# A change to a kernel

A Trainium2 kernel in raw Bass. Each change is traced through the code before it is run; then its result is given, and at the end why.

## The inputs

From the reference program:

~~~python
kernel_name = 'mk_hybrid_d2_jaxref_r8_b90b2f'
~~~

The reference program's inputs, by name, type and shape:

~~~text
L0_attn_a_x: float32 [8, 256, 128]
L0_attn_a_w_aq: float32 [128, 8, 128]
L0_attn_a_w_ak: float32 [128, 8, 128]
L0_attn_a_w_av: float32 [128, 8, 128]
L0_attn_a_w_ao: float32 [8, 128, 128]
L0_attn_b_Wq: float32 [128, 128]
L0_attn_b_bq: float32 [128]
L0_attn_b_Wk: float32 [128, 128]
L0_attn_b_bk: float32 [128]
L0_attn_b_Wv: float32 [128, 128]
L0_attn_b_bv: float32 [128]
L0_attn_b_Wp: float32 [128, 128]
L0_attn_b_bp: float32 [128]
L0_attn_b_Wo: float32 [128, 128]
L0_attn_b_bo: float32 [128]
L0_attn_b_u: float32 [1, 16, 1, 8]
L0_attn_b_v: float32 [1, 16, 1, 8]
L0_ffn_Wr: float32 [128, 8]
L0_ffn_br: float32 [8]
L0_ffn_W_up: float32 [4, 128, 341]
L0_ffn_b_up: float32 [4, 341]
L0_ffn_W_down: float32 [8, 341, 128]
L0_ffn_b_down: float32 [8, 128]
L1_attn_a_Wq: float32 [128, 128]
L1_attn_a_Wk: float32 [128, 128]
L1_attn_a_Wv: float32 [128, 128]
L1_attn_a_Wo: float32 [128, 128]
L1_attn_a_bo: float32 [128]
L1_attn_b_qkv_w: float32 [384, 128]
L1_attn_b_temperature: float32 [16, 1, 1]
L1_attn_b_proj_w: float32 [128, 128]
L1_attn_b_proj_b: float32 [128]
L1_ffn_gate_w: float32 [16, 128]
L1_ffn_expert_bias: float32 [16]
L1_ffn_w1: float32 [16, 128, 128]
L1_ffn_w2: float32 [16, 128, 128]
L1_ffn_w3: float32 [16, 128, 128]
L1_ffn_sw1: float32 [128, 128]
L1_ffn_sw2: float32 [128, 128]
L1_ffn_sw3: float32 [128, 128]
~~~

## The kernel

This version passes the check below. Parts that the changes do not touch are left out, as marked.

~~~python
from contextlib import ExitStack
import numpy as np
import concourse.bass as bass
from concourse import mybir
P = 128
BATCH, SEQ, DM = 8, 256, 128
TILES = BATCH * SEQ // P
PER = SEQ // P
EPS = 1e-5
BIG = 1e30
ALU = mybir.AluOpType
ACT = mybir.ActivationFunctionType
AX = mybir.AxisListType
# ... lines 14 to 26 left out
def linker(engine, sem, start, passed=None):
# ... lines 28 to 35 left out
def wait_if(engine, sem, value):
    if not isinstance(value, int) or value > 0:
        engine.wait_ge(sem, value)
# ... lines 39 to 45 left out
    for it in range(PER):
        nc.vector.bn_stats(B["stats"][:, it, :], tile_of(X, PER * b + it)).then_inc(S["stats"], 1)
    wait_apart(dve, S["stats"], PER * b + PER, S["dve_passed"])
    for it in range(PER):
# ... lines 50 to 54 left out
    for it in range(PER):
        nc.vector.tensor_scalar(B["xn"][:, it, :], tile_of(X, PER * b + it), B["mv"][:, it, 0:1], B["rstd"][:, it:it + 1],
                                ALU.subtract, ALU.mult).then_inc(S["xn"], 1)
# ... lines 58 to 63 left out
CHUNK = 512
# ... lines 65 to 71 left out
def dve_layernorm_all(nc, dve, S, B, X, after=nothing):
# ... lines 73 to 79 left out
    def standardise(c):
        dve.wait_ge(S["rstd"], c + 1)
        for n in range(c * CT, (c + 1) * CT):
            xn = nc.vector.tensor_scalar(B["xn"][:, n, :], X[:, n, :], B["mv"][:, n, 0:1], B["rstd"][:, n:n + 1],
# ... lines 84 to 99 left out
def pe_router(nc, pe, S, B, ident, turned, zT, router_w, logits, loads, after=nothing):
# ... lines 101 to 113 left out
            mm = nc.tensor.transpose(turned[c % len(turned)][:, t, :], B["xn"][:, c * CT + t, :], ident[:])
# ... lines 115 to 118 left out
def act_router(nc, act, S, turned, zT, after=nothing):
# ... lines 120 to 126 left out
DEPTH = 4
# ... lines 128 to 130 left out
ALLK = sum(KEYS)
# ... lines 132 to 139 left out
def wide_attention(nc, stage, X, ident, weights, loaded, x_rest_loaded, sp_beside, pool_beside, pool_last):
    with ExitStack() as ctx:
        def sb(name, shape, dt=F32):
            return ctx.enter_context(nc.sbuf_tensor(f"{stage}_{name}", shape, dt))
        def ps(name, shape, dt=F32):
            return ctx.enter_context(nc.psum_tensor(f"{stage}_{name}", shape, dt))
        B = layernorm_buffers(sb)
        wq, wk, wv, wo, rot, mask = (weights[name] for name in ("wq", "wk", "wv", "wo", "rot", "mask"))
        xT = [sb(f"xT{i}", [P, SEQ]) for i in range(2)]
# ... lines 149 to 154 left out
        nmax = sb("nmax", [P, DEPTH, PER])
# ... lines 156 to 159 left out
        pT = sb("pT", [P, DEPTH, ALLK])
# ... lines 161 to 166 left out
        ps_o = ps("ps_o", [P, 512])
        S = semaphores(nc, stage, LN_SEMS + """mhalf v_mm v qk_mm swapped by_cos by_sin qk scores sneg0 sneg1
            exp total inv probn p_tr pT o oT r x""")
        def pe_transpose_x(pe, b):
            wait_if(pe, S["xn"], PER * b + PER)
            wait_if(pe, S["xT"], b)
            wait_if(pe, S["x"], PER * (b - 2))
            for it in range(PER):
                mm = nc.tensor.transpose(ps_x[:, it * P:(it + 1) * P], B["xn"][:, it, :], ident[:])
            mm.then_inc(S["xn_T"], 1)
        def act_xT(act, b, par):
            wait_if(act, S["xn_T"], b + 1)
            wait_if(act, S["qk_mm"], WH * (b - 1))
            wait_if(act, S["v_mm"], 4 * (b - 1))
            nc.scalar.copy(xT[par][:], ps_x[:, 0:SEQ]).then_inc(S["xT"], 1)
# ... lines 182 to 202 left out
            nc.tensor.matmul(ps_qk[h % 2][:, 1, :], wk[:, h, :], xT[par][:], start=True, stop=True).then_inc(S["qk_mm"], 1)
# ... lines 204 to 274 left out
        def pe_values(pe, b, par, h):
            n, d = WH * b + h, h % DEPTH
            wait_if(pe, S["pT"], n + 1)
            wait_if(pe, S["oT"], n)
            if h == 0:
                wait_if(pe, S["v"], 4 * b + 4)
            nc.tensor.matmul(ps_o[:, 0:SEQ], v[par][:, 0, h * WD:(h + 1) * WD], pT[:, d, 0:SEQ], start=True, stop=False)
            nc.tensor.matmul(ps_o[:, P:SEQ], v[par][:, 1, h * WD:(h + 1) * WD], pT[:, d, SEQ:ALLK], start=False,
                             stop=True).then_inc(S["o"], 1)
        def act_oT(act, b, par, h):
            n = WH * b + h
            wait_if(act, S["o"], n + 1)
            if h == 0:
                wait_if(act, S["r"], PER * (b - 1))
            nc.scalar.copy(oT[par][:, h, :], ps_o[:, 0:SEQ]).then_inc(S["oT"], 1)
# ... lines 290 to 304 left out
        def has(b):
            return not isinstance(b, int) or 0 <= b < BATCH
# ... lines 307 to 395 left out
HEADS, HD = 16, 8
SLOT = 64
PAIRS = HEADS // 2
QUAD = 4
QUADS = HEADS // QUAD
GROUPS = HEADS // 2 * PER
KROWS = 6 * HD
COLS = 32
def group(n):
    quad, t, s = n // 4, n // 2 % 2, n % 2
# ... lines 406 to 416 left out
def narrow_weights(nc, ctx, stage, args):
    def sb(name, width, rows=P):
        return ctx.enter_context(nc.sbuf_tensor(f"{stage}_{name}", [rows, width], F32))
# ... lines 420 to 433 left out
def narrow_attention(nc, stage, kind, X, ident, ident_bf, constants, weights, args):
    rel, causal, l2 = kind == "rel", kind == "causal", kind == "l2"
    exp_scale = 1.0 if l2 else float(1.0 / np.sqrt(np.float32(HD)))
    with ExitStack() as ctx:
        def sb(name, shape, dt=F32):
            return ctx.enter_context(nc.sbuf_tensor(f"{stage}_{name}", shape, dt))
        def ps(name, shape, dt=F32):
            return ctx.enter_context(nc.psum_tensor(f"{stage}_{name}", shape, dt))
        B = layernorm_buffers(sb) | {"mhalf": constants["mhalf"]}
        wqkv, wo, bo = (weights[name] for name in ("wqkv", "wo", "bo"))
        q3, k3, v1, ones = (constants[name] for name in ("q3", "k3", "v1", "ones"))
        qkv = sb("qkv", [P, TILES, 3 * DM])
        xT = sb("xT", [P, SEQ])
# ... lines 447 to 450 left out
        nmax = sb("nmax", [P, PER, HEADS])
        pT = sb("pT", [P, PER, HEADS, SEQ])
# ... lines 453 to 457 left out
        ps_o = ps("ps_o", [P, 2, SEQ])
        ps_t = [ps(f"ps_t{i}", [P, 512]) for i in range(2)]
        ps_n = [ps(f"ps_n{i}", [P, 2, SEQ]) for i in range(2)]
# ... lines 461 to 463 left out
        S = semaphores(nc, stage, LN_SEMS + """sp_passed act_passed qkv_mm qkv
            q3 k3 q_hi k_hi v1 q_tr k_tr qT_a qT_b kT_a kT_b scores nmax pv oU turned rinv o o_tr oT r x dve_stack pool_stack""")
        if not rel:
            nrest = sb("nrest", [P, PER, HEADS])
            m3 = constants["m3"]
            mT = sb("mT", [P, SEQ], BF16)
# ... lines 470 to 502 left out
        def slots(t3, it, first, n, step=1):
# ... lines 504 to 560 left out
        def pe_transpose_x(pe, b):
            wait_if(pe, S["xn"], PER * b + PER)
            if rel:
                wait_if(pe, S["x"], PER * (b - 3))
                wait_if(pe, S["o"], 2 * (b - 3) + 1)
            else:
                wait_if(pe, S["x"], PER * (b - 2))
            for it in range(PER):
                mm = nc.tensor.transpose(ps_x[:, it * P:(it + 1) * P], B["xn"][:, it, :], ident[:])
            mm.then_inc(S["xn_T"], 1)
# ... lines 571 to 582 left out
        def act_xT(act, b):
            wait_if(act, S["xn_T"], b + 1)
            wait_if(act, S["qkv_mm"], PER * b)
            nc.scalar.copy(xT[:], ps_x[:, 0:SEQ]).then_inc(S["xT"], 1)
        def act_qkv(act, b):
            for it in range(PER):
                wait_if(act, S["qkv_mm"], PER * b + it + 1)
                nc.scalar.copy(tile_of(qkv, PER * b + it), ps_t[it][:, 0:3 * DM]).then_inc(S["qkv"], 1)
# ... lines 591 to 615 left out
        def dve_sources(dve, b):
# ... lines 617 to 622 left out
            if l2:
# ... lines 624 to 629 left out
                for it in range(PER):
# ... lines 631 to 633 left out
                    nc.vector.tensor_tensor(heads_of(qk[:, it, 0:DM]), heads_of(sq[:, it, 0:DM]),
                                            tinv[:, :, None].to_broadcast([P, HEADS, HD]), ALU.mult).then_inc(S["scaled"], 1)
                wait_if(dve, S["scaled"], PER * b + PER)
        def act_stack(act, b, *tiles):
            for it in tiles or range(PER):
                sources_ready(act, b, it, True)
                wait_apart(act, S["q_tr"], 2 * b, S["act_passed"])
                nc.scalar.copy(slots(q3, it, 0, 3), rep(q_source(b, it), 3)).then_inc(S["q_hi"], 1)
                wait_apart(act, S["k_tr"], 2 * b, S["act_passed"])
                nc.scalar.copy(slots(k3, it, 0, 2, 3), rep(k_source(b, it), 2))
                nc.scalar.copy(slots(k3, it, 5, 1), rep(k_source(b, it), 1)).then_inc(S["k_hi"], 1)
        def split_q(dve, link, t3, rest, q, it, hi, count, done):
            wait_if(dve, hi, count)
# ... lines 647 to 679 left out
        def pe_transpose_q(pe, b, projected, groups_done=0):
            wait_if(pe, S["q3"], PER * b + PER)
            for h, e in enumerate("ab"):
                wait_if(pe, S["qkv"], PER * projected)
                if rel:
                    wait_if(pe, S["pT"], groups_done)
                pe_transpose(q3, h, S["q_tr"])
        def pe_transpose_k(pe, b, groups_done=0):
            wait_if(pe, S["k3"], PER * b + PER)
            for h, e in enumerate("ab"):
                wait_if(pe, S["qT_" + e], b + 1)
                if rel:
                    wait_if(pe, S["pT"], groups_done)
# ... lines 693 to 700 left out
        def pe_scores(pe, b, par, n):
            quad, it, s, hs = group(n)
            if n == 0:
                for name in ("qT_a", "qT_b", "kT_a", "kT_b"):
                    wait_if(pe, S[name], b + 1)
                if not rel:
                    wait_if(pe, S["mT"], b)
            wait_if(pe, S["nmax"], GROUPS * b + n - 1)
            keys = P * (it + 1) if causal else SEQ
# ... lines 710 to 716 left out
        def dve_max(dve, b, n):
            quad, it, s, hs = group(n)
            wait_if(dve, S["scores"], GROUPS * b + n + 1)
            keys = P * (it + 1) if causal else SEQ
            nc.vector.tensor_reduce(pair_of(nmax[:, it, :], quad, s), ps_n[s][:, :, 0:keys], AX.X, ALU.max,
                                    negate=True).then_inc(S["nmax"], 1)
        def dve_negmax(dve, b):
# ... lines 724 to 728 left out
            wait_if(dve, S["nmax"], GROUPS * b + GROUPS)
# ... lines 730 to 740 left out
        def act_mT(act, b):
            wait_if(act, S["m_tr"], b + 1)
            wait_if(act, S["scoresT"], GROUPS * b)
            nc.scalar.copy(mT[:], ps_m).then_inc(S["mT"], 1)
        def pe_scoresT(pe, b, par, n):
            quad, jt, s, hs = group(n)
# ... lines 747 to 750 left out
            q0 = P * jt if causal else 0
# ... lines 752 to 759 left out
        def act_exp(act, b, n):
            quad, jt, s, hs = group(n)
            q0 = P * jt if causal else 0
            wait_if(act, S["scoresT"], GROUPS * b + n + 1)
            wait_if(act, S["pv"], QUADS * (b - 1) + quad + 1)
            nc.scalar.activation(pair_of(pT[:, jt, :, q0:SEQ], quad, s), ps_w[s][:, :, q0:SEQ], ACT.Exp,
                                 scale=exp_scale).then_inc(S["expd"], 1)
        def act_v1(act, b):
            wait_if(act, S["qkv"], PER * b + PER)
            wait_apart(act, S["pv"], QUADS * b, S["act_passed"])
            for it in range(PER):
                copied = nc.scalar.copy(v1[:, it, :, 0:HD], heads_of(tile_of(qkv, PER * b + it)[:, 2 * DM:3 * DM]))
            copied.then_inc(S["v1"], 1)
        def pe_values(pe, b, quad):
            wait_if(pe, S["pT" if rel else "expd"], GROUPS * b + 4 * quad + 4)
            if quad == 0:
                wait_if(pe, S["v1"], b + 1)
            if quad % 2 == 0:
                wait_if(pe, S["oU"], 2 * b + quad // 2)
            for jt in range(PER):
                q0 = P * jt if causal else 0
                for j in range(QUAD):
                    h = QUAD * quad + j
                    mm = nc.tensor.matmul(ps_o[COLS * j:COLS * (j + 1), quad % 2, q0:SEQ], v1[:, jt, h, :], pT[:, jt, h, q0:SEQ],
                                          start=jt == 0, stop=jt == PER - 1)
            mm.then_inc(S["pv"], 1)
        def act_oU(act, b, half):
            wait_if(act, S["pv"], QUADS * b + 2 * half + 2)
            wait_if(act, S["turned"], 2 * (b - 1) + half + 1)
            nc.scalar.copy(oU[:, half, :, :], ps_o[:]).then_inc(S["oU"], 1)
        def pe_turn_back(pe, b, half, projected):
            wait_if(pe, S["oU"], 2 * b + half + 1)
            wait_if(pe, S["x"], PER * b)
            wait_if(pe, S["xT"], projected)
# ... lines 794 to 814 left out
        def act_oT(act, b):
            wait_if(act, S["o_tr"], b + 1)
            wait_if(act, S["r"], PER * b)
            nc.scalar.copy(oT[:], ps_x[:, 0:SEQ]).then_inc(S["oT"], 1)
# ... lines 819 to 835 left out
        def act_stack_v(act, b):
            for it in range(PER):
                wait_if(act, S["qv"], PER * b + it + 1)
                wait_if(act, S["qv_tr"], 2 * b)
                nc.scalar.copy(slots(qv3, it, 0, 3), rep(qv[:, it, :], 3)).then_inc(S["qv_hi"], 1)
# ... lines 841 to 844 left out
        def pe_transpose_v(pe, b, groups_done):
            wait_if(pe, S["qv3"], PER * b + PER)
            wait_if(pe, S["pT"], groups_done)
# ... lines 848 to 865 left out
        def act_psb(act, b, n):
# ... lines 867 to 870 left out
            nc.scalar.copy(psb[:, k, s:QUAD:2, 1:SEQ + 1], ps_w[s][:]).then_inc(S["psb"], 1)
        def dve_add_max(dve, b, n):
# ... lines 873 to 879 left out
            taken.then_inc(S["nmax"], 1)
        def act_prob(act, b, n):
            quad, it, s, hs = group(n)
            wait_if(act, S["nmax"], GROUPS * b + n + 1)
# ... lines 884 to 888 left out
        def pe_transpose_p(pe, b, n, before, turn):
# ... lines 890 to 894 left out
            wait_if(pe, S["pT"], GROUPS * b + n - 1)
# ... lines 896 to 900 left out
        def dve_pT(dve, b, n):
            quad, it, s, hs = group(n)
            wait_if(dve, S["p_tr"], GROUPS * b + n + 1)
            wait_if(dve, S["pv"], QUAD * (b - 1) + quad + 1)
            dst = pT[:, :, QUAD * quad + s:QUAD * quad + s + 3:2, it * P:(it + 1) * P].rearrange("p j r i -> p r j i")
            nc.vector.tensor_copy(dst, ps_t[n % 2][:].rearrange("p (r j i) -> p r j i", r=2, j=PER)).then_inc(S["pT"], 1)
# ... lines 907 to 913 left out
        def sp_read(sp, b, quad):
# ... lines 915 to 917 left out
            if not isinstance(b, int) or b > 0:
                wait_apart(sp, S["nmax"], GROUPS * (b - 1) + 4 * quad + 4, S["sp_passed"])
# ... lines 920 to 925 left out
        def has(b):
            return not isinstance(b, int) or 0 <= b < BATCH
# ... lines 928 to 1127 left out
        def program(eng, turn):
# ... lines 1129 to 1133 left out
            for b in range(BATCH - 2, BATCH + 1):
# ... lines 1135 to 1152 left out
        clear_semaphores(nc, S)
SLOTS = 6
ROWS = SLOTS * HD
SUMS = 3
# ... lines 1157 to 1162 stand in the diff
def paired_attention(nc, stage, kind, X, ident, ident_bf, constants, weights, masks=None):
    causal, l2 = kind == "causal", kind == "l2"
    exp_scale = 1.0 if l2 else float(1.0 / np.sqrt(np.float32(HD)))
    with ExitStack() as ctx:
        def sb(name, shape, dt=F32):
            return ctx.enter_context(nc.sbuf_tensor(f"{stage}_{name}", shape, dt))
        def ps(name):
            return ctx.enter_context(nc.psum_tensor(f"{stage}_{name}", [P, 512], F32))
        B = layernorm_buffers(sb) | {"mhalf": constants["mhalf"]}
# ... lines 1172 to 1175 left out
        wqk = sb("wqk", [P, 2, DM])
        xT = sb("xT", [P, XRING, SEQ])
        hi = sb("hi", [P, 2, SEQ], BF16)
        rest = sb("rest", [P, 2, SEQ])
        mid = sb("mid", [P, 2, SEQ], BF16)
        lo = sb("lo", [P, 2, SEQ], BF16)
        nmax = sb("nmax", [P, 2, PER, HEADS])
        mrest = sb("mrest", [P, PER, HEADS])
        m3 = sb("m3", [P, PER, SUMS * HEADS], BF16)
        mT = sb("mT", [P, SEQ], BF16)
        v1 = sb("v1", [P, 2, PER, HEADS, COLS])
        pT = sb("pT", [P, PER, HEADS, SEQ])
        oU = sb("oU", [P, 2, SEQ])
# ... lines 1189 to 1197 stand in the diff
            stacked0 stacked1 stacked2 stacked3 scores nmax msplit m3 m_tr mT m_written m_in0 m_in1
            scoresT expd v_mm v1 pv oU turned rinv o o_tr oT r x set wqk kset""")
        if causal:
            steps, tri = masks["steps"], masks["tri"]
            S |= semaphores(nc, stage, "kept")
        if l2:
            temp = weights["temperature"]
            tinv = sb("tinv", [P, HEADS])
# ... lines 1206 to 1209 left out
            factor = sb("factor", [P, 2 * PER, HEADS])
            qkn = sb("qkn", [P, 2 * PER, DM])
            S |= semaphores(nc, stage, "square floor rn factor qkn qk_tr temp")
        def bank(t):
            return t[:].rearrange("p (a i) -> p a i", a=2)
        def has(b):
            return 0 <= b < BATCH
        def upto(b):
            return min(max(b, 0), BATCH)
        def rows(s, n):
            return slice(SLOT * s, SLOT * s + n)
        def pair_columns(t, quad, s):
            first = s * SIDE + 2 * quad
            return t[:, first:first + 2]
        def keys_of(it):
            return P * (it + 1) if causal else SEQ
        def of_quads(t, sub, part):
            first = 2 * HD * sub + HD * part
# ... lines 1228 to 1253 stand in the diff
            for a in range(2):
                for it in range(PER):
                    mm = nc.tensor.transpose(bank(ps_b)[:, a, it * P:(it + 1) * P], qkn[:, 2 * it + a, :], ident[:])
# ... lines 1257 to 1273 stand in the diff
            h, q0 = hs[r], first_query(jt)
            mm = nc.tensor.matmul(bank(ps_w[s])[:, r, q0:SEQ], kT[rows(s, WROWS), b % RING, h // 2, jt * P:(jt + 1) * P],
                                  qT[rows(s, WROWS), b % RING, h // 2, q0:SEQ], start=True, stop=True)
            if r == 1:
                mm.then_inc(S["scoresT"], 1)
        def pe_scores(pe, b, n, r):
# ... lines 1280 to 1286 stand in the diff
                nc.tensor.matmul(out[:, keys - P:keys], steps[rows(s, SLOT), SLOT:SLOT + P], tri[rows(s, SLOT), :], start=False,
                                 stop=False)
                mm = nc.tensor.matmul(out[:, keys - SLOT:keys], steps[rows(s, SLOT), 0:P], tri[rows(s, SLOT), 0:SLOT],
                                      start=False, stop=True)
            if r == 1:
                mm.then_inc(S["scores"], 1)
        def pe_step(pe, t, n):
            if has(t):
                if n == 0:
                    pe.wait_ge(S[f"m_in{t % 2}"], 32 * (t // 2 + 1))
                wait_if(pe, S["expd"], GROUPS * t + n - 1)
# ... lines 1298 to 1304 stand in the diff
                if has(t):
# ... lines 1306 to 1327 stand in the diff
                    mm = nc.tensor.transpose(ps_c[:, c * P:(c + 1) * P], oU[:, half, it * P:(it + 1) * P], ident[:])
            mm.then_inc(S["turned"], 1)
        def pe_transpose_o(pe, b):
            wait_if(pe, S["o"], 2 * b + 2)
            for it in range(PER):
                mm = nc.tensor.transpose(ps_c[:, it * P:(it + 1) * P], o[:, it, :], ident[:])
            mm.then_inc(S["o_tr"], 1)
        def pe_output(pe, b):
            wait_if(pe, S["oT"], b + 1)
            for it in range(PER):
                out = ps_c[:, SEQ + it * P:SEQ + (it + 1) * P]
                nc.tensor.matmul(out, oT[:, it * P:(it + 1) * P], wo[:], start=True, stop=False)
                mm = nc.tensor.matmul(out, ones[:], bo[:], start=False, stop=True)
            mm.then_inc(S["r"], 1)
        def pe_turn(pe, t):
# ... lines 1343 to 1380 stand in the diff
            wait_if(act, S["v_mm"], b + 1)
# ... lines 1382 to 1388 stand in the diff
            copied.then_inc(S["v1"], 1)
# ... lines 1390 to 1396 stand in the diff
            wait_if(act, S["scoresT"], GROUPS * b + n + 1)
            wait_if(act, S["pv"], QUADS * (b - 1) + quad + 1)
            nc.scalar.activation(pair_of(pT[:, jt, :, q0:SEQ], quad, s), bank(ps_w[s])[:, :, q0:SEQ], ACT.Exp,
                                 scale=exp_scale).then_inc(S["expd"], 1)
        def act_oU(act, b):
            wait_if(act, S["pv"], QUADS * b + QUADS)
            wait_if(act, S["turned"], b)
            nc.scalar.copy(oU[:], bank(ps_o)).then_inc(S["oU"], 1)
        def act_oT(act, b):
            wait_if(act, S["o_tr"], b + 1)
            wait_if(act, S["r"], b)
            nc.scalar.copy(oT[:], ps_c[:, 0:SEQ]).then_inc(S["oT"], 1)
        def act_turn(act, t):
# ... lines 1410 to 1431 stand in the diff
            dve.wait_ge(S["stats"], PER * b + PER)
            for it in range(PER):
                nc.vector.bn_aggr(B["mv"][:, it, :], B["stats"][:, it, :]).then_inc(S["var"], 1)
        def dve_standardise_of(dve, b):
            dve.wait_ge(S["rstd"], b + 1)
            wait_if(dve, S["xn_T"], b)
            for it in range(PER):
                nc.vector.tensor_scalar(B["xn"][:, it, :], X[:, PER * b + it, :], B["mv"][:, it, 0:1], B["rstd"][:, it:it + 1],
                                        ALU.subtract, ALU.mult).then_inc(S["xn"], 1)
        def dve_scale(dve, b):
            dve.wait_ge(S["factor"], 2 * b + 2)
            wait_if(dve, S["qk_tr"], b)
            by = factor[:, :, None, :].to_broadcast([P, 2 * PER, HD, HEADS])
            nc.vector.tensor_tensor(qkn[:].rearrange("p a (e h) -> p a e h", e=HD),
                                    ps_b[:].rearrange("p (a e h) -> p a e h", a=2 * PER, e=HD), by, ALU.mult
                                    ).then_inc(S["qkn"], 1)
        def dve_rest(dve, b):
            dve.wait_ge(S["hi"], b + 1)
            wait_if(dve, S["lo"], b)
            nc.vector.tensor_tensor(rest[:], bank(ps_b), hi[:], ALU.subtract).then_inc(S["rest"], 1)
        def dve_max(dve, b, n):
            quad, it, _, _ = group(n)
            s = 1 - n % 2
# ... lines 1455 to 1461 stand in the diff
            turned = ps_c[:].rearrange("p (g c) -> p g c", c=2 * HD)
            nc.vector.reciprocal(rinv[:], turned[:, :, HD]).then_inc(S["rinv"], 1)
            dve.wait_ge(S["rinv"], b + 1)
            wait_if(dve, S["o_tr"], b)
            for sub in range(2):
                def part(t):
                    return t.rearrange("p g (s j e) -> p g s j e", s=2, j=QUAD)[:, :, sub]
                by = rinv[:].rearrange("p (g j s) -> p g j s", j=QUAD, s=2)[:, :, :, sub]
                nc.vector.tensor_tensor(part(o[:].rearrange("p i (a c) -> p (i a) c", a=2)),
                                        turned.rearrange("p (g j s) c -> p g j s c", j=QUAD, s=2)[:, :, :, sub, 0:HD],
                                        by[:, :, :, None].to_broadcast([P, 2 * PER, QUAD, HD]), ALU.mult).then_inc(S["o"], 1)
        def dve_residual(dve, b):
            dve.wait_ge(S["r"], b + 1)
            x = X[:, PER * b:PER * b + PER, :]
            nc.vector.tensor_tensor(x, ps_c[:, SEQ:].rearrange("p (i c) -> p i c", i=PER), x, ALU.add).then_inc(S["x"], 1)
        def dve_turn(dve, t):
# ... lines 1478 to 1497 stand in the diff
            pool.wait_ge(S["vareps"], b + 1)
            nc.gpsimd.tensor_tensor(B["rstd"][:], B["veps"][:], B["mhalf"][:], ALU.pow).then_inc(S["rstd"], 1)
        def pool_norm(pool, b):
# ... lines 1501 to 1511 left out
            nc.gpsimd.tensor_tensor(to[:, :, 0, :], of[:, :, 0:1].to_broadcast([P, PER, HEADS]),
                                    tinv[:, None, :].to_broadcast([P, PER, HEADS]), ALU.mult).then_inc(S["factor"], 1)
            nc.gpsimd.tensor_copy(to[:, :, 1, :], of[:, :, 1:2].to_broadcast([P, PER, HEADS])).then_inc(S["factor"], 1)
        def pool_split(pool, b):
            pool.wait_ge(S["rest"], b + 1)
            wait_if(pool, S["written"], 96 * b)
            nc.gpsimd.tensor_copy(mid[:], rest[:]).then_inc(S["mid"], 1)
            pool.wait_ge(S["mid"], b + 1)
            nc.gpsimd.tensor_tensor(lo[:], rest[:], mid[:], ALU.subtract).then_inc(S["lo"], 1)
        def pool_maxima(pool, b):
            link = linker(pool, S["msplit"], 4 * b)
            part = [m3[:, :, k * HEADS:(k + 1) * HEADS] for k in range(SUMS)]
            pool.wait_ge(S["nmax"], GROUPS * b + GROUPS)
            wait_if(pool, S["m_tr"], b)
            link(nc.gpsimd.tensor_copy(part[0], nmax[:, b % 2]))
            link(nc.gpsimd.tensor_tensor(mrest[:], nmax[:, b % 2], part[0], ALU.subtract))
            link(nc.gpsimd.tensor_copy(part[1], mrest[:]))
            link(nc.gpsimd.tensor_tensor(mrest[:], mrest[:], part[1], ALU.subtract))
            nc.gpsimd.tensor_copy(part[2], mrest[:]).then_inc(S["m3"], 1)
        def pool_keep(pool, b, n):
            quad, jt, s, hs = group(n)
            diagonal = pair_of(pT[:, jt, :, jt * P:(jt + 1) * P], quad, s)
# ... lines 1534 to 1536 left out
        def pool_set_v1(pool):
            nc.gpsimd.memset(v1[:], 0.0).then_inc(S["set"], 1)
            pool.wait_ge(S["set"], 1)
            of = v1[:].rearrange("p u i h c -> p (u i) h c")
            for k in range(2 * PER):
                for sub in range(2):
                    nc.gpsimd.memset(of_quads(of[:, k], sub, 1), 1.0).then_inc(S["set"], 1)
        def pool_turn(pool, t):
            if has(t + 1):
                pool_maxima(pool, t + 1)
# ... lines 1547 to 1560 stand in the diff
            sp.wait_ge(S["m_written"], 16 * b + 16)
            of = maxima[b].rearrange("(k s r) i -> s k r i", s=2, r=SIDE)
            for s in range(2):
                sp.dma_start(qT[SLOT * s + ROWS:SLOT * s + WROWS, b % RING], of[s]).then_inc(S[f"m_in{b % 2}"], 16)
        def sp_stacks(sp, b):
            for name, part, signal in (("hi", hi, "hi"), ("mid", mid, "mid"), ("lo", lo, "lo")):
# ... lines 1567 to 1575 left out
                for s in range(2):
                    sp.dma_start(to[rows(s, ROWS), b % RING], of[s]).then_inc(S[f"stacked{b % RING}"], 16)
        def sp_turn(sp, t):
            if has(t + 1):
# ... lines 1580 to 1586 stand in the diff
                for t in TURNS:
                    pe_turn(pe, t)
            @block.scalar
            def _(act):
                for a in range(2):
                    nc.scalar.copy(wqk[:, a, :].rearrange("p (e s r) -> p r s e", s=2, r=SIDE),
                                   wqkv[:, a * DM:(a + 1) * DM].rearrange("p (r s e) -> p r s e", s=2, e=HD)
                                   ).then_inc(S["wqk"], 1)
                for t in TURNS:
                    act_turn(act, t)
            @block.vector
            def _(dve):
                if l2:
# ... lines 1600 to 1603 left out
                for t in TURNS:
                    dve_turn(dve, t)
            @block.gpsimd
            def _(pool):
                for t in TURNS:
                    pool_turn(pool, t)
            @block.sync
            def _(sp):
                for s in range(2):
                    to = kT[SLOT * s + ROWS:SLOT * s + WROWS].rearrange("p a b i -> p (a b) i")
                    sp.dma_start(to, constants["ones_bf"][:, None, :].to_broadcast([SUMS, RING * SIDE, SEQ])).then_inc(S["kset"], 16)
# ... lines 1615 to 1618 left out
def token_choice_ffn(nc, stage, X, ident, args, out=None):
    E, ALL = EXPERTS1, EXPERTS1 + 1
    with ExitStack() as ctx:
        def sb(name, shape, dt=F32):
            return ctx.enter_context(nc.sbuf_tensor(f"{stage}_{name}", shape, dt))
        def ps(name, shape, dt=F32):
            return ctx.enter_context(nc.psum_tensor(f"{stage}_{name}", shape, dt))
        B = all_layernorm_buffers(sb)
# ... lines 1627 to 1646 left out
        ps_a = [ps(f"ps_a{i}", [P, CHUNK]) for i in range(2)]
        ps_b = [ps(f"ps_b{i}", [P, CHUNK]) for i in range(2)]
        ps_y = [ps(f"ps_y{i}", [P, CT, P]) for i in range(2)]
        turned = [ps("turned", [P, CT, P])]
        S = semaphores(nc, stage, ALL_LN_SEMS + """cleared loaded logits step exps gates weights0 weights1
            up silu gated down x out_stored""")
# ... lines 1653 to 1684 left out
        def act_logits(act):
            act.wait_ge(S["router"], CHUNKS)
            nc.scalar.copy(logits[:], ps_l[:]).then_inc(S["logits"], 1)
# ... lines 1688 to 1690 left out
        def pe_up(pe, e, k, c):
# ... lines 1692 to 1696 left out
            nc.tensor.matmul(ps_a[c % 2][:], w[:, k, 0, :], zT[:, tok], start=True, stop=True).then_inc(S["up"], 1)
            nc.tensor.matmul(ps_b[c % 2][:], w[:, k, 1, :], zT[:, tok], start=True, stop=True).then_inc(S["up"], 1)
# ... lines 1699 to 1714 left out
        def act_silu(act, e, c):
# ... lines 1716 to 1718 left out
            nc.scalar.activation(act_h[:, c % 2, :], ps_a[c % 2][:], ACT.Silu).then_inc(S["silu"], 1)
# ... lines 1720 to 1725 left out
        def dve_gated(dve, e, k, c):
# ... lines 1727 to 1730 left out
            nc.vector.tensor_tensor(hT[:, c % 2, :], ps_b[c % 2][:], act_h[:, c % 2, :], ALU.mult).then_inc(S["gated"], 1)
# ... lines 1732 to 1837 left out
def expert_choice_ffn(nc, stage, X, ident, reloaded, args):
    E = EXPERTS0
    with ExitStack() as ctx:
        def sb(name, shape, dt=F32):
            return ctx.enter_context(nc.sbuf_tensor(f"{stage}_{name}", shape, dt))
        def ps(name, shape, dt=F32):
            return ctx.enter_context(nc.psum_tensor(f"{stage}_{name}", shape, dt))
        B = all_layernorm_buffers(sb)
# ... lines 1846 to 1849 left out
        earlier = sb("earlier", [P, P])
# ... lines 1851 to 1884 left out
        rest = sb("rest", [P, TILES, E])
# ... lines 1886 to 1903 left out
        S = semaphores(nc, stage, ALL_LN_SEMS + """cleared loaded weights stored step exps shifted_logits probs V
            counted summed bits hot picked sums tokens xg_T xgT up mid down
            weighed y added """ + " ".join(f"gather{i}" for i in range(GATHERS)))
# ... lines 1907 to 1911 left out
        with nc.Block() as block:
            @block.sync
            def _(sp):
# ... lines 1915 to 1928 left out
                for c in range(CHUNKS):
                    sp.wait_ge(S["xn"], c + 1)
                    dst = z_d[c * CHUNK:(c + 1) * CHUNK, :].rearrange("(n p) c -> p n c", p=P)
                    sp.dma_start(dst, B["xn"][:, c * CT:(c + 1) * CT, :]).then_inc(S["stored"], 16)
# ... lines 1933 to 1947 left out
            def _(pe):
                pe_router(nc, pe, S, B, ident, ps_x, zT, wr, ps_lt, SMALL)
                pe.wait_ge(S["probs"], 1)
                nc.tensor.transpose(ps_xa[:, 0:P], flat(prob), ident[:]).then_inc(S["V"], 1)
# ... lines 1952 to 1960 left out
                nc.tensor.transpose(ps_xa[:, P:2 * P], slot[:], ident[:]).then_inc(S["V"], 1)
# ... lines 1962 to 2048 left out
        def dve_tokens(dve, e):
# ... lines 2050 to 2055 left out
            nc.vector.tensor_reduce(weight[:, e, :], sums[:, :, 2:5], AX.X, ALU.add).then_inc(S["tokens"], 1)
# ... lines 2057 to 2174 left out
def network(nc, A, out):
    with ExitStack() as ctx:
        X = ctx.enter_context(nc.sbuf_tensor("X", [P, TILES, DM], F32))
        ident = ctx.enter_context(nc.sbuf_tensor("ident", [P, P], F32))
        ident_bf = ctx.enter_context(nc.sbuf_tensor("ident_bf", [P, P], BF16))
# ... lines 2180 to 2268 left out
    half = WD // 2
# ... lines 2270 to 2281 left out
    earlier = (same * (r[:, None] < r[None, :])).astype(np.float32)
# ... lines 2283 to 2319 left out
~~~

## The check

Each version is built for the chip and then run in the instruction-level simulator with its race detector on. The run must end, and the outputs must be finite and agree with the reference within bounds. A version can fail by a data race, a semaphore race, a deadlock, NaN or inf, wrong values, a read of memory that it has not written, or a refusal by the build. The simulator fills memory that was never written with NaN and refuses most reads of bytes that still belong to an earlier tile.

## Change 1, to the kernel above

~~~diff
--- before.py
+++ after.py
@@ -1157,6 +1157,7 @@
 WROWS = ROWS + SUMS
 RING = 4
 XRING = 6
+NBANKS = 3
 SIDE = HEADS // 2
 Q_SLOTS = {"hi": slice(0, 3), "mid": slice(3, 5), "lo": slice(5, 6)}
 K_SLOTS = {"hi": slice(1, 6, 2), "mid": slice(0, 5, 4), "lo": slice(2, 3)}
@@ -1189,9 +1190,9 @@
         rinv = sb("rinv", [P, 2 * HEADS])
         o = sb("o", [P, PER, DM])
         oT = sb("oT", [P, SEQ])
-        ps_n = [ps(f"ps_n{i}") for i in range(2)]
+        ps_n = [ps(f"ps_n{i}") for i in range(NBANKS)]
         ps_w = [ps(f"ps_w{i}") for i in range(2)]
-        ps_o, ps_a, ps_b, ps_c = ps("ps_o"), ps("ps_a"), ps("ps_b"), ps("ps_c")
+        ps_o, ps_b, ps_c = ps("ps_o"), ps("ps_b"), ps("ps_c")
         stacks = nc.dram_tensor(f"{stage}_stacks", [BATCH, 2, SLOTS, P, SEQ], BF16)
         maxima = nc.dram_tensor(f"{stage}_maxima", [BATCH, SUMS * HEADS, SEQ], BF16)
         S = semaphores(nc, stage, """dve_passed pool_passed stats var vareps rstd xn xn_T xT qk_mm hi rest mid lo written
@@ -1228,26 +1229,24 @@
             return t.rearrange("p (q j) c -> p q j c", j=QUAD)[:, sub::2, :, first:first + HD]
         def first_query(jt):
             return P * jt if causal else 0
+        def scores_bank(b, n):
+            return bank(ps_n[(GROUPS * b + n) % NBANKS])
         def pe_transpose_x(pe, b):
             wait_if(pe, S["xn"], PER * b + PER)
-            wait_if(pe, S["mT"], upto(b - 2))
-            wait_if(pe, S["v1"], upto(b - 3))
-            for it in range(PER):
-                mm = nc.tensor.transpose(ps_a[:, it * P:(it + 1) * P], B["xn"][:, it, :], ident[:])
+            wait_if(pe, S["rest"], b)
+            for it in range(PER):
+                mm = nc.tensor.transpose(ps_b[:, it * P:(it + 1) * P], B["xn"][:, it, :], ident[:])
             mm.then_inc(S["xn_T"], 1)
-        def pe_project_qk(pe, b):
+        def pe_project_qk(pe, b, i):
             wait_if(pe, S["xT"], b + 1)
-            wait_if(pe, S["rest"], b)
-            wait_if(pe, S["hi"], b)
             if b == 0:
                 pe.wait_ge(S["wqk"], 2)
             x = xT[:, b % XRING, :]
-            for i in range(2):
-                if l2:
-                    mm = nc.tensor.matmul(bank(ps_b)[:, i, :], x[:, i * P:(i + 1) * P], wqk[:].rearrange("p a c -> p (a c)"),
-                                          start=True, stop=True)
-                else:
-                    mm = nc.tensor.matmul(bank(ps_b)[:, i, :], wqk[:, i, :], x, start=True, stop=True)
+            if l2:
+                mm = nc.tensor.matmul(bank(ps_b)[:, i, :], x[:, i * P:(i + 1) * P], wqk[:].rearrange("p a c -> p (a c)"),
+                                      start=True, stop=True)
+            else:
+                mm = nc.tensor.matmul(bank(ps_b)[:, i, :], wqk[:, i, :], x, start=True, stop=True)
             mm.then_inc(S["qk_mm"], 1)
         def pe_transpose_qk(pe, b):
             wait_if(pe, S["qkn"], b + 1)
@@ -1257,17 +1256,16 @@
             mm.then_inc(S["qk_tr"], 1)
         def pe_project_v(pe, b):
             wait_if(pe, S["xT"], upto(b + 4))
-            wait_if(pe, S["mT"], b + 1)
-            for it in range(PER):
-                mm = nc.tensor.matmul(ps_a[:, SEQ + it * P:SEQ + (it + 1) * P], xT[:, b % XRING, it * P:(it + 1) * P],
+            wait_if(pe, S["x"], b - 1)
+            for it in range(PER):
+                mm = nc.tensor.matmul(ps_c[:, SEQ + it * P:SEQ + (it + 1) * P], xT[:, b % XRING, it * P:(it + 1) * P],
                                       wqkv[:, 2 * DM:3 * DM], start=True, stop=True)
             mm.then_inc(S["v_mm"], 1)
         def pe_transpose_m(pe, b):
             wait_if(pe, S["m3"], b + 1)
-            wait_if(pe, S["xT"], upto(b + 3))
             wait_if(pe, S["v1"], b)
             for it in range(PER):
-                mm = nc.tensor.transpose(ps_a[:].bitcast(BF16)[0:SUMS * HEADS, it * P:(it + 1) * P], m3[:, it, :], ident_bf[:])
+                mm = nc.tensor.transpose(ps_c[:].bitcast(BF16)[0:SUMS * HEADS, it * P:(it + 1) * P], m3[:, it, :], ident_bf[:])
             mm.then_inc(S["m_tr"], 1)
         def pe_scoresT(pe, b, n, r):
             quad, jt, s, hs = group(n)
@@ -1280,7 +1278,7 @@
             quad, it, _, _ = group(n)
             s = 1 - n % 2
             h, keys = QUAD * quad + s + 2 * r, keys_of(it)
-            out = bank(ps_n[s])[:, r, 0:keys]
+            out = scores_bank(b, n)[:, r, 0:keys]
             mm = nc.tensor.matmul(out, qT[rows(s, ROWS), b % RING, h // 2, it * P:(it + 1) * P],
                                   kT[rows(s, ROWS), b % RING, h // 2, 0:keys], start=True, stop=not causal)
             if causal:
@@ -1298,7 +1296,7 @@
             if has(t + 2):
                 if n == 0:
                     pe.wait_ge(S[f"stacked{(t + 2) % RING}"], 64 * ((t + 2) // RING + 1))
-                wait_if(pe, S["nmax"], GROUPS * (t + 2) + n - 1)
+                wait_if(pe, S["nmax"], GROUPS * (t + 2) + n + 1 - NBANKS)
             if t == 0 and n == 0:
                 pe.wait_ge(S["kset"], 32)
             for r in range(2):
@@ -1306,22 +1304,21 @@
                     pe_scoresT(pe, t, n, r)
                 if has(t + 2):
                     pe_scores(pe, t + 2, n, r)
-        def pe_values(pe, b, quad):
-            half, sub = quad // 2, quad % 2
+        def pe_values(pe, b, quad, jt):
+            half, sub, q0 = quad // 2, quad % 2, first_query(jt)
             wait_if(pe, S["kept" if causal else "expd"], GROUPS * b + 4 * quad + 4)
             if quad == 0:
                 wait_if(pe, S["v1"], b + 1)
                 wait_if(pe, S["oU"], b)
-            for jt in range(PER):
-                q0 = first_query(jt)
-                for j in range(QUAD):
-                    h = QUAD * quad + j
-                    mm = nc.tensor.matmul(bank(ps_o)[COLS * j:COLS * (j + 1), half, q0:SEQ], v1[:, b % 2, jt, h, :],
-                                          pT[:, jt, h, q0:SEQ], start=jt == 0 and sub == 0, stop=jt == PER - 1 and sub == 1)
-            mm.then_inc(S["pv"], 1)
+            for j in range(QUAD):
+                h = QUAD * quad + j
+                mm = nc.tensor.matmul(bank(ps_o)[COLS * j:COLS * (j + 1), half, q0:SEQ], v1[:, b % 2, jt, h, :],
+                                      pT[:, jt, h, q0:SEQ], start=jt == 0 and sub == 0, stop=jt == PER - 1 and sub == 1)
+            if jt == PER - 1:
+                mm.then_inc(S["pv"], 1)
         def pe_turn_back(pe, b):
             wait_if(pe, S["oU"], b + 1)
-            wait_if(pe, S["x"], b)
+            wait_if(pe, S["mT"], upto(b + 2))
             for it in range(PER):
                 for half in range(2):
                     c = 2 * it + half
@@ -1343,38 +1340,41 @@
             for n in range(GROUPS):
                 if has(t) or has(t + 2):
                     pe_step(pe, t, n)
-                if has(t - 1) and n == 2:
-                    pe_values(pe, t - 1, QUADS - 1)
+                if has(t + 4) and n == 0:
+                    pe_transpose_x(pe, t + 4)
+                if has(t - 1) and n in (2, 3):
+                    pe_values(pe, t - 1, QUADS - 1, n - 2)
                 if has(t + 1) and n == 3:
                     pe_transpose_m(pe, t + 1)
-                if has(t + 4) and n == 4:
-                    pe_transpose_x(pe, t + 4)
+                if has(t + 4) and n in (3, 4):
+                    pe_project_qk(pe, t + 4, n - 3)
                 if has(t - 1) and n == 5:
                     pe_turn_back(pe, t - 1)
-                if has(t) and n in (6, 10, 14):
-                    pe_values(pe, t, (n - 6) // 4)
-                if has(t + 4) and n == 7:
-                    pe_project_qk(pe, t + 4)
+                if has(t) and n >= 6 and n % 4 >= 2:
+                    pe_values(pe, t, (n - 6) // 4, n % 4 - 2)
                 if has(t - 1) and n == 8:
                     pe_transpose_o(pe, t - 1)
-                if has(t + 1) and n == 9:
-                    pe_project_v(pe, t + 1)
+                if l2 and has(t + 4) and n == 9:
+                    pe_transpose_qk(pe, t + 4)
                 if has(t - 1) and n == 11:
                     pe_output(pe, t - 1)
-                if l2 and has(t + 4) and n == 12:
-                    pe_transpose_qk(pe, t + 4)
+                if has(t + 1) and n == 13:
+                    pe_project_v(pe, t + 1)
         def act_xT(act, b):
             wait_if(act, S["xn_T"], b + 1)
             wait_if(act, S["v_mm"], b + 1 - XRING)
-            nc.scalar.copy(xT[:, b % XRING, :], ps_a[:, 0:SEQ]).then_inc(S["xT"], 1)
+            nc.scalar.copy(xT[:, b % XRING, :], ps_b[:, 0:SEQ]).then_inc(S["xT"], 1)
         def act_square(act, b):
-            wait_if(act, S["qk_mm"], b + 1)
+            wait_if(act, S["qk_mm"], 2 * b + 2)
             wait_if(act, S["floor"], b)
             for c in range(2 * PER):
                 nc.scalar.activation(sq[:, c, :], ps_b[:, c * DM:(c + 1) * DM], ACT.Square, accum_out=ss[:, c:c + 1]
                                      ).then_inc(S["square"], 1)
         def act_hi(act, b):
-            wait_if(act, S["qk_tr" if l2 else "qk_mm"], b + 1)
+            if l2:
+                wait_if(act, S["qk_tr"], b + 1)
+            else:
+                wait_if(act, S["qk_mm"], 2 * b + 2)
             wait_if(act, S["written"], 96 * b)
             nc.scalar.copy(hi[:], bank(ps_b)).then_inc(S["hi"], 1)
         def act_v1(act, b):
@@ -1382,7 +1382,7 @@
             wait_if(act, S["pv"], QUADS * (b - 1))
             if b == 0:
                 act.wait_ge(S["set"], 1 + 4 * PER)
-            v = ps_a[:, SEQ:].rearrange("p (i q c) -> p i q c", i=PER, q=QUADS)
+            v = ps_c[:, SEQ:].rearrange("p (i q c) -> p i q c", i=PER, q=QUADS)
             for sub in range(2):
                 for it in range(PER):
                     copied = nc.scalar.copy(of_quads(v1[:, b % 2, it], sub, 0), v[:, it, sub::2, :].rearrange("p q (j e) -> p q j e", e=HD))
@@ -1390,7 +1390,7 @@
         def act_mT(act, b):
             wait_if(act, S["m_tr"], b + 1)
             wait_if(act, S["m_written"], 16 * b)
-            nc.scalar.copy(mT[0:SUMS * HEADS, :], ps_a[:].bitcast(BF16)[0:SUMS * HEADS, 0:SEQ]).then_inc(S["mT"], 1)
+            nc.scalar.copy(mT[0:SUMS * HEADS, :], ps_c[:].bitcast(BF16)[0:SUMS * HEADS, 0:SEQ]).then_inc(S["mT"], 1)
         def act_exp(act, b, n):
             quad, jt, s, hs = group(n)
             q0 = first_query(jt)
@@ -1410,22 +1410,20 @@
             for n in range(GROUPS):
                 if has(t):
                     act_exp(act, t, n)
-                if has(t - 1) and n == 2:
+                if has(t + 4) and n == 1:
+                    act_xT(act, t + 4)
+                if has(t - 1) and n == 4:
                     act_oU(act, t - 1)
-                if has(t + 1) and n == 3:
+                if has(t + 1) and n == 4:
                     act_mT(act, t + 1)
-                if has(t + 4) and n == 4:
-                    act_xT(act, t + 4)
-                if l2 and has(t + 4) and n == 7:
-                    act_square(act, t + 4)
-                if not l2 and has(t + 4) and n == 7:
+                if has(t + 4) and n == 5:
+                    act_square(act, t + 4) if l2 else act_hi(act, t + 4)
+                if has(t - 1) and n == 9:
+                    act_oT(act, t - 1)
+                if l2 and has(t + 4) and n == 10:
                     act_hi(act, t + 4)
-                if has(t - 1) and n == 8:
-                    act_oT(act, t - 1)
-                if has(t + 1) and n == 9:
+                if has(t + 1) and n == 14:
                     act_v1(act, t + 1)
-                if l2 and has(t + 4) and n == 12:
-                    act_hi(act, t + 4)
         def dve_statistics_of(dve, b):
             for it in range(PER):
                 nc.vector.bn_stats(B["stats"][:, it, :], X[:, PER * b + it, :]).then_inc(S["stats"], 1)
@@ -1455,7 +1453,7 @@
             wait_if(dve, S["scores"], GROUPS * b + n + 1)
             if n == 0:
                 wait_if(dve, S["m3"], b - 1)
-            nc.vector.tensor_reduce(pair_columns(nmax[:, b % 2, it, :], quad, s), bank(ps_n[s])[:, :, 0:keys_of(it)], AX.X,
+            nc.vector.tensor_reduce(pair_columns(nmax[:, b % 2, it, :], quad, s), scores_bank(b, n)[:, :, 0:keys_of(it)], AX.X,
                                     ALU.max, negate=True).then_inc(S["nmax"], 1)
         def dve_divide(dve, b):
             dve.wait_ge(S["turned"], b + 1)
@@ -1478,20 +1476,20 @@
             for n in range(GROUPS):
                 if has(t + 2):
                     dve_max(dve, t + 2, n)
-                if has(t + 4) and n == 0:
-                    dve_statistics_of(dve, t + 4)
-                if has(t + 4) and n == 2:
-                    dve_standardise_of(dve, t + 4)
                 if has(t - 1) and n == 6:
                     dve_divide(dve, t - 1)
-                if not l2 and has(t + 4) and n == 9:
+                if l2 and has(t + 4) and n == 8:
+                    dve_scale(dve, t + 4)
+                if not l2 and has(t + 4) and n == 8:
                     dve_rest(dve, t + 4)
-                if l2 and has(t + 4) and n == 10:
-                    dve_scale(dve, t + 4)
+                if has(t + 5) and n == 10:
+                    dve_statistics_of(dve, t + 5)
+                if l2 and has(t + 4) and n == 11:
+                    dve_rest(dve, t + 4)
                 if has(t - 1) and n == 12:
                     dve_residual(dve, t - 1)
-                if l2 and has(t + 4) and n == 14:
-                    dve_rest(dve, t + 4)
+                if has(t + 5) and n == 14:
+                    dve_standardise_of(dve, t + 5)
         def pool_rstd_of(pool, b):
             pool.wait_ge(S["var"], PER * b + PER)
             nc.gpsimd.tensor_scalar(B["veps"][:], B["mv"][:, :, 1], EPS, None, ALU.add).then_inc(S["vareps"], 1)
@@ -1547,14 +1545,14 @@
             for n in range(GROUPS):
                 if causal and has(t):
                     pool_keep(pool, t, n)
-                if has(t + 4) and n == 0:
-                    pool_rstd_of(pool, t + 4)
                 if t == -2 and n == 3:
                     pool_set_v1(pool)
-                if l2 and has(t + 4) and n == 8:
+                if l2 and has(t + 4) and n == 6:
                     pool_norm(pool, t + 4)
-                if has(t + 4) and n == (15 if l2 else 10):
+                if has(t + 4) and n == (12 if l2 else 9):
                     pool_split(pool, t + 4)
+                if has(t + 5) and n == (14 if l2 else 12):
+                    pool_rstd_of(pool, t + 5)
         def sp_maxima(sp, b):
             sp.wait_ge(S["mT"], b + 1)
             sp.dma_start(maxima[b], mT[0:SUMS * HEADS, :]).then_inc(S["m_written"], 16)
@@ -1580,7 +1578,7 @@
                 sp_maxima(sp, t + 1)
             if has(t + 4):
                 sp_stacks(sp, t + 4)
-        TURNS = range(-4, BATCH + 1)
+        TURNS = range(-5, BATCH + 1)
         with nc.Block() as block:
             @block.tensor
             def _(pe):
~~~

### Trace

1. The diff, hunk by hunk.
- NBANKS = 3: `ps_n` grows from 2 to 3 tensors and `ps_a` goes.
- `scores_bank`: scores move to bank `(GROUPS*b+n) % 3`.
- `pe_transpose_x`: `ps_a` to `ps_b`, and waits on `mT` and `v1` are replaced by `rest`.
- `pe_project_qk`: split by `i`, one `qk_mm` increment each, and its own waits on `rest` and `hi` are gone.
- `pe_project_v`: `ps_c[:, SEQ:]`, and its `mT` wait is replaced by `x`.
- `pe_transpose_m`: `ps_c` as BF16, its `xT` wait gone.
- `pe_scores` and `pe_step`: new bank, `nmax` wait at `n + 1 - NBANKS`.
- `pe_values`: split by `jt`.
- `pe_turn_back`: `x` wait replaced by `mT, upto(b + 2)`.
- `pe_turn`, `act_turn`, `dve_turn`, `pool_turn`: reordered; statistics, rstd and standardise run at t + 5.
- ACT: `act_xT` reads `ps_b`; `act_v1` and `act_mT` read `ps_c`; `qk_mm` counts are doubled.
- `dve_max`: new bank.
- `TURNS` starts at -5.

2. PSUM space: `ps_n` 3, `ps_w` 2, `ps_o`, `ps_b`, `ps_c`, each [P, 512] fp32, one 2 KiB bank. The total is 8, the number the Trainium skill gives in its PSUM page. It fits.

3. Scores ring. Does a write meet the DVE's read? Group g = 16b+n uses bank g % 3, whose last user is g-3. The wait is `nmax` >= g-2, so groups 0 to g-3 have been reduced. For g = 0, 1, 2 the count is at most 0 and `wait_if` skips it. For g = 16 (b = 1, n = 0), bank 1, the wait is 14, and group 13 (bank 1) is the 14th. Exact. PE issues no other writer of these banks.

4. `ps_b`. `pe_transpose_x(b)` waits `rest` >= b. `dve_rest(b-1)` itself waited on `hi`, so both last readers of batch b-1 are done. `pe_project_qk(b, 0)` waits `xT` >= b+1, after ACT's copy. Part i = 1 follows on the same queue. The readers `act_square` and `act_hi` wait `qk_mm` >= 2b+2, both parts. Under l2, `dve_scale` waits `factor`; its chain back to `square` passes through left-out lines of `pool_norm`. `pe_transpose_qk` waits `qkn`, and `act_hi` waits `qk_tr`. No printed line leaves a gap here.

5. Do the split value matmuls break accumulation? `start` and `stop` conditions and the matmul order within `ps_o` are unchanged. Other PE instructions in between write other banks (step at n = 3 writes `ps_w` and `ps_n`; `pe_project_qk` and `pe_transpose_m` write `ps_b` and `ps_c`). `pv` rises once per quad, at jt = 1. Closed by `if jt == PER - 1`.

6. `ps_c`, PE order in turn t: `pe_transpose_m(t+1)` at n = 3, `pe_turn_back(t-1)` at 5, `pe_transpose_o(t-1)` at 8, `pe_output(t-1)` at 11, `pe_project_v(t+1)` at 13.
- Project_v, b = t+1: waits `x` >= t, so the residual of batch t-1 has read `r`, and before it `oT` was copied. Closed.
- Next turn's transpose_m, b' = t+2: waits `v1` >= t+2, so `act_v1(t+1)` is done. Closed.

7. Between transpose_m and turn_back: is ACT's read of `m_tr` finished before `ps_c` is overwritten? Take t = 1. `pe_transpose_m(2)` writes `ps_c` BF16 columns 0:256 on 48 partitions, and `m_tr` becomes 3. `act_mT(2)` reads it and raises `mT` to 3. `pe_turn_back(0)` waits `oU` >= 1 and `mT` >= upto(2) = 2. The value 2 was reached by `act_mT(1)` in turn 0. Covering batch 2 would take 3. The removed waits agree: `pe_transpose_x(t+4)` asked `upto(b-2)` = t+2, and `pe_project_v(t+1)` asked `b+1` = t+2, whereas the new one asks t+1.

8. Does another wait cover it? ACT at n = 4 runs `act_exp(1, 4)`, then `act_oU(0)`, then `act_mT(2)`. `oU` >= 1 fires before `act_mT(2)` starts. PE's waits up to n = 5 include `expd` >= 16t+4 (from `act_exp(t, 3)`, earlier than mT), `nmax` (DVE only), `xT` >= t+5 (ACT n = 1, earlier), and before `pv` `kept` (causal) or `expd` (l2) of t-1. `S["v1"]` and `m_in` concern earlier batches. No ACT increment after `act_mT(2)` is awaited by PE before turn_back. The pair is unordered.

9. Overlap in time: `act_oU(0)` completes, PE is released to transpose into `ps_c[:, 0:P]`, and ACT next reads `ps_c` bytes 0 to 511 on partitions 0:48. Same bytes, same bank and quadrants, so it is both a data race and the bank collision described by the Trainium skill on PSUM. It repeats for t = 1 to 6. At t = 7 there is no transpose_m(8), and `upto` gives 8, which is enough.

10. Could something hang first? Turn t, n = 14: `dve_standardise_of(t+5)` needs `rstd`, from Pool at n = 12 (14 for l2), which needs `var` from DVE n = 10. `pool_split` needs `rest` from DVE n = 8 or 11, earlier than Pool n = 9 or 12. Under causal, the visible `pool_keep` calls up to n = 12 depend on exps that need `nmax` only up to about n = 10. `act_oU(t-1)` at ACT n = 4 needs `pv` from PE n = 3. `act_v1` at 14 follows project_v at 13. `project_v` needs `x` from DVE n = 12. No cycle appears.

11. `xT` ring of 6: `act_xT(b)` waits `v_mm` >= b-5, so project_v(b-6) has read the slot. Closed. `xn` is rewritten after `xn_T` >= b, and the PE transpose of t+4 is at n = 0 of the same turn. Closed.

12. Weighing: space, score ring, `ps_b`, `xT` and progress hold. The `mT` count in `pe_turn_back` is one short, with no other order between PE's write and ACT's read of `ps_c`. The missing edge is there on every schedule and is first met in turn 1. Stale or overwritten maxima could also shift values, but the race detector should speak first. The forecast is a data race on `ps_c`.

Verdict before the run: it fails with a data race (chance of passing: 4 in 100).

### Result

The version failed with a data race.

~~~text
PsumBankConflict: PSUM bank conflict (core 0): PE WRITE(a2_ps_c) and the earlier Activation READ(a2_ps_c) both use PSUM bank 7, partitions 0-31, and nothing orders them: the earlier instruction is Activation instruction #1065 and engine PE is only synchronized with Activation instructions through #1064.
Prior Instruction I-13381 : ACT TensorCopy wait:S[a2_m_written]>=32 out=[dt.bfloat16@a2_mT_set:[[256, 48], [1, 256]]] in=[dt.bfloat16@a2_ps_c_set:[[1024, 48], [1, 256]]]  update:S[a2_mT]++1
Current Instruction I-11960 :  PE Matmult wait:S[a2_mT]>=2 out=[dt.float32@a2_ps_c_set:[[512, 128], [1, 128]]] in=[dt.float32@ident_set:[[128, 128], [1, 128]], dt.float32@a2_oU_set:[[512, 128], [1, 128]]] start_tensor_calc=True stop_tensor_calc=True is_transpose=True tile_size=(128, 128) tile_position=(0, 0) 
~~~

## Trying a fix

Step 7 found it: `S[a2_mT]>=2` on PE's Matmult is `upto(b + 2)` at b = 0, while Activation's #1065 reads batch 2's maxima. The repair must count 3. The removed `x` wait also leaves `pe_turn_back(7)` unordered after `dve_residual(6)`, because turn 7 has no `pe_project_v`.

~~~diff
--- before.py
+++ after.py
@@ -1319,5 +1319,6 @@
         def pe_turn_back(pe, b):
             wait_if(pe, S["oU"], b + 1)
-            wait_if(pe, S["mT"], upto(b + 2))
+            wait_if(pe, S["mT"], upto(b + 3))
+            wait_if(pe, S["x"], b)
             for it in range(PER):
                 for half in range(2):
~~~

With b = t - 1, `upto(b + 3)` covers `act_mT(t + 1)`, and the cap of 8 serves turns 7 and 8. ACT reaches that copy at n = 4, fed by PE at n = 3, so PE at n = 5 cannot deadlock. `x` >= b asks for the previous turn's residual, which needs nothing later from PE. The remaining risk is another handover hidden by the first race, perhaps resting on left-out lines; the printed ones appear ordered. Chance of passing: 86 in 100.

The patched version passed the check.

The pass confirms that the two waits together close both orders in the simulator; no chip ran this version. The patch cures the fault. It gives up the overlap of `pe_turn_back` with ACT's copy of the next maxima. The `x` wait adds order only in turn 8, since `pe_project_v` already asked for as much in turns 1 to 7. No run tested that line alone, so its need rests on the code.

## Why change 1 failed

The deciding rule, in the message and the Trainium skill's PSUM page, keeps two engines apart by bank and quadrant. Before the change the maxima lay in `ps_a` and `pe_turn_back` wrote `ps_c`, and its `x` wait guarded the residual's read. By that page a real overlap raises `PSUM_COLLISION` and can corrupt the read, so a chip is exposed; no run shows the timing there.

The trace in hindsight. Step 7 decided it, and step 8 excluded the other waits, in agreement with the message. One detail of step 5 is false: it names `pe_project_qk` and `pe_transpose_m` as issued between the split value matmuls, but at n = 3 both come after the second part. Its conclusion stands, since neither writes `ps_o`. The omission: step 1 lists the removed `x` wait of `pe_turn_back`, yet step 6 tests `x` only for `pe_project_v` and stops before turn 8. The patched version restores that wait, so no run showed the second race by itself. Step 4's l2 chain and the causal part of step 10 rested on left-out lines; the pass of the patched version supports them in the simulator as far as the network runs those two kinds, and its calls are left out.

To carry over. When PSUM regions are merged into one bank or the issue order changes, check for each access that the waits order it after the latest earlier access by each other engine to the same bank and quadrant, and recompute their counts. Repeat this for the last turns, where a guarded call that carried a wait no longer runs.
